# A change to a kernel

A Trainium2 kernel in raw Bass. Each change is traced through the code before it is run; then its result is given, and at the end why.

## The inputs

From the reference program:

~~~python
kernel_name = 'mk_gnn_preln_d4_gnn_r32_7e2ba3'
~~~

The reference program's inputs, by name, type and shape:

~~~text
x: float32 [3125, 128]
src: int32 [100000]
dst: int32 [100000]
edge_attr_16: float32 [100000, 16]
L0_gnn_Wl: float32 [128, 128]
L0_gnn_bl: float32 [128]
L0_gnn_Wr: float32 [128, 128]
L0_gnn_br: float32 [128]
L1_gnn_W: float32 [128, 128]
L1_gnn_a: float32 [4, 80]
L2_gnn_Ws: float32 [5, 128, 128]
L2_gnn_bs: float32 [5, 128]
L3_gnn_W: float32 [128, 128]
L3_gnn_b: float32 [128]
~~~

## The kernel

This version passes the check below. Parts that the changes do not touch are left out, as marked.

~~~python
import concourse.bass as bass
from concourse import mybir
from concourse.alu_op_type import AluOpType as ALU
from contextlib import ExitStack
import numpy as np
F32 = mybir.dt.float32
F16 = mybir.dt.float16
BF16 = mybir.dt.bfloat16
I32 = mybir.dt.int32
I16 = mybir.dt.int16
ACT = mybir.ActivationFunctionType
AX = mybir.AxisListType
P = 128
NODES = 3125
EDGES = 100000
D = 128
TILES = -(-NODES // P)
PAD_NODES = P * TILES
STEPS = -(-EDGES // P)
PAD_EDGES = P * STEPS
HEADS, HEAD_D, EDGE_F = 4, 32, 16
ROUNDS = 5
RING = 2
K = 17
CHUNKS = STEPS // K
LOOPS = CHUNKS // RING
assert K * CHUNKS == STEPS and LOOPS * RING == CHUNKS
KP = 3
KG = K - KP
PARTS = 3
HOT_TILES = 5
HOT_GROUPS = TILES // HOT_TILES
assert HOT_TILES * HOT_GROUPS == TILES
FETCHED = CHUNKS * KP
BIG = 3.4028234e38
# ... lines 36 to 39 left out
WIDE = D + HEADS
# ... lines 41 to 46 left out
P_SAGE, P_ATT, P_MAX, P_GCN_S, P_GCN_D = 0, 1, 2, 2 + ROUNDS, 3 + ROUNDS
J_L, J_R, J_WH, J_CONV, J_GCN = 0, 1, 2, 3, 3 + ROUNDS
class Steps:
    def __init__(self, eng, sem):
        self.eng, self.sem, self.n, self.at, self.outer = eng, sem, 0, None, []
    def __call__(self, ins):
        self.begin(ins)
        self.wait()
    def begin(self, ins):
        ins.then_inc(self.sem, 1)
        self.n += 1
    def wait(self):
        self.eng.wait_ge(self.sem, self.value())
# ... lines 60 to 68 left out
def build(nc, x, src, dst, edge_attr, Wl, Wr, W1, W2T, W3T, bl, br, b2, b3, att, out):
    es = ExitStack()
    with es:
        def sb(name, shape, dt=F32):
            return es.enter_context(nc.sbuf_tensor(name, shape, dt))
# ... lines 74 to 77 left out
        src_term_table = nc.dram_tensor("src_term_table", (PAD_NODES, HEADS), F32).ap()
# ... lines 79 to 84 left out
        X = sb("X", [P, TILES, D])
        H = sb("H", [P, TILES, D])
        R = sb("R", [P, TILES, D])
        U = sb("U", [P, TILES, D])
        V = sb("V", [P, TILES, D])
# ... lines 90 to 92 left out
        key = sb("key", [P, STEPS])
        dst_f = sb("dst_f", [P, STEPS])
        cont = [sb("cont_s", [P, STEPS]), sb("cont_d", [P, STEPS])]
        limit = sb("limit", [P, STEPS])
        sorted_sb = sb("sorted_sb", [P, STEPS, PAYLOAD])
        terms = sb("terms", [P, STEPS, HEADS])
        dst_hi, dst_lo = (terms[:].rearrange("p s h -> p (s h)")[:, h * STEPS:(h + 1) * STEPS] for h in range(2))
# ... lines 100 to 122 left out
        parts = take([TILES, PARTS, WIDE], BF16)
        fetched = take([KP, PARTS * WIDE])
        in_v = V[:].rearrange("p t d -> p (t d)").bitcast(BF16)
        HOT_SIZE = HOT_TILES * KP * P
        node_hot = [sb(f"node_hot{g}", [P, HOT_TILES, KP * P], BF16)[:] for g in range(2)] \
            + [in_v[:, g * HOT_SIZE:(g + 1) * HOT_SIZE].rearrange("p (t e) -> p t e", t=HOT_TILES)
               for g in range(HOT_GROUPS - 2)]
        ids_row = [sb(f"ids_row{s}", [P, KP * P], I16) for s in range(RING)]
        id_columns = sb("id_columns", [P, FETCHED])
        id_rows = sb("id_rows", [P, P], I16)
        node_id = sb("node_id", [P, TILES])
        gathered = [sb(f"gathered{s}", [P, K, WIDE]) for s in range(RING)]
        scanned = [sb(f"scanned{s}", [P, K, D]) for s in range(RING)]
        index_ring = [sb(f"index_ring{s}", [P, K], I32) for s in range(RING)]
        hi_hot = [scanned[s][:].rearrange("p k d -> p (k d)").bitcast(F16)[:, 0:K * P]
                  .rearrange("p (k n) -> p k n", k=K) for s in range(RING)]
        in_r = R[:].rearrange("p t d -> p (t d)").bitcast(F16)
# ... lines 140 to 153 left out
        place_products = gathered[0][:].rearrange("p k w -> p (k w)")[:, 0:K * TILES]\
            .rearrange("p (k t) -> p k t", k=K)
        attr_products = gathered[1][:].rearrange("p k w -> p (k w)")[:, 0:K * HEADS * EDGE_F]\
            .rearrange("p (k h f) -> p k h f", k=K, h=HEADS)
# ... lines 158 to 167 left out
        key0_i = [sb("key0_s", [P, 1], I32), sb("key0_d", [P, 1], I32)]
        key_before_f = sb("key_before_f", [P, 1])
        key_before_i = sb("key_before_i", [P, 1], I32)
# ... lines 171 to 174 left out
        tmp_1 = sb("tmp_1", [P, 1])
# ... lines 176 to 178 left out
        state = sb("state", [P, D])
        joined_T = sb("joined_T", [P, P + 1])
        fix_rows = sb("fix_rows", [P, D])
        logit = sb("logit", [P, K, HEADS])
        top = sb("top", [P, K])
        stat = sb("stat", [P, TILES])
# ... lines 185 to 190 stand in the diff
        bias_2 = sb("bias_2", [P, ROUNDS, D])
        att_w = sb("att_w", [P, HEADS, 2 * HEAD_D + EDGE_F])
        bank = [es.enter_context(nc.psum_tensor(f"bank{b}", [P, 512], F32)) for b in range(8)]
        delta_ps = bank[0][:, 0:TILES * (K + 1)].rearrange("p (t k) -> p t k", k=K + 1)
        place_ps = bank[1][:, 0:K * TILES].rearrange("p (k t) -> p k t", k=K)
        same_ps = [bank[3 + s][:, :].rearrange("p (j e) -> p j e", j=GROUP) for s in range(RING)]
# ... lines 197 to 237 left out
        key0_made = sem("key0_made")
# ... lines 239 to 243 left out
        gathering = sem("gathering")
# ... lines 245 to 272 left out
        src_terms_loaded = sem("src_terms_loaded")
        first_terms_read = sem("first_terms_read")
# ... lines 275 to 277 left out
        ids_stored = sem("ids_stored")
        parts_ready = sem("parts_ready")
        ids_loaded = [sem(f"ids_loaded{s}") for s in range(RING)]
        node_hot_made = sem("node_hot_made")
        node_hot_used = sem("node_hot_used")
# ... lines 283 to 292 left out
        chunk = lambda n: bass.ds(n * K, K)
        ID_SPANS = [(a, min(P, FETCHED - a)) for a in range(0, FETCHED, P)]
        @block.sync
        def _(sp):
# ... lines 297 to 300 left out
            with nc.allow_non_contiguous_dma(reason="one word of each partition"):
                sp.dma_start(key_before_i[1:P, :], per_edge(dst)[0:P - 1, STEPS - 1:STEPS]).then_inc(edges_loaded, 16)
            sp.dma_start(X[:], by_node(x)).then_inc(x_loaded, 16)
            for tile, a in ((w_l[:], Wl), (w_r[:], Wr), (w_1[:], W1), (w_3[:], W3T),
                            (w_2[:], W2T.rearrange("r i o -> i r o")),
                            (bias_l[:], bl.broadcast_to([P, D])), (bias_r[:], br.broadcast_to([P, D])),
                            (bias_3[:], b3.broadcast_to([P, D])),
                            (bias_2[:].rearrange("p r d -> p (r d)"), b2.broadcast_to([P, ROUNDS * D])),
                            (att_w[:].rearrange("p h a -> p (h a)"),
                             att.broadcast_to([P, HEADS * (2 * HEAD_D + EDGE_F)]))):
                sp.dma_start(tile, a).then_inc(weights_loaded, 16)
            sp.dma_start(src_term_at_start[0:PAD_EDGES, :].rearrange("(p s) h -> p (s h)", s=STEPS),
                         terms[:].rearrange("p s h -> p (s h)")).then_inc(zeros_stored, 16)
            for r in running:
                sp.dma_start(r[ZERO_ROW:ZERO_ROW + 1, :], terms[0:1, 0:D // HEADS, :].rearrange("p s h -> p (s h)"))\
                    .then_inc(zeros_stored, 16)
                sp.dma_start(r[SPARE:SCAN_ROWS, :], terms[:, 0:D // HEADS, :].rearrange("p s h -> p (s h)"))\
                    .then_inc(zeros_stored, 16)
            sp.sem_inc(payload_free, RING)
            with sp.Fori(0, LOOPS) as i:
# ... lines 321 to 327 left out
            def store_ids(order):
                for c, (a, m) in enumerate(ID_SPANS):
                    sp.wait_ge(id_rows_made, order * len(ID_SPANS) + c + 1)
                    sp.dma_start(fetched_ids[order][a:a + m, :], id_rows[0:m, :]).then_inc(ids_stored, 16)
            def store_ends(order):
                sp.wait_ge(ends_made, order + 1)
                with nc.allow_non_contiguous_dma(reason="a word of each node"):
                    sp.dma_start(by_node(end_table[order]), end[order][:].unsqueeze(2)).then_inc(ends_stored, 16)
            store_ends(0)
            def store_table(groups_before, rows):
                for g, (a, m) in enumerate(TILE_GROUPS):
                    sp.wait_ge(table_ready, groups_before + g + 1)
                    sp.dma_start(by_node(table)[:, a:a + m, :], rows[:, a:a + m, :]).then_inc(table_stored, 16)
            def store_running(pass_no, order):
                with sp.Fori(0, LOOPS) as i:
                    for s in range(RING):
                        n = i * RING + s + pass_no * CHUNKS
                        sp.wait_ge(chunk_scanned, n + 1)
                        sp.dma_start(running_pk[order][:, bass.ds((i * RING + s) * (K * D), K * D)],
                                     scanned[s][:].rearrange("p k d -> p (k d)")).then_inc(running_stored, 16)
                        sp.wait_ge(running_stored, (n + 1) * 16)
                        sp.sem_inc(scan_slot_free, 1)
            sp.sem_inc(scan_slot_free, RING)
            store_ids(0)
            store_table(0, H)
            store_running(P_SAGE, 0)
            sp.wait_ge(src_terms_ready, 1)
            with nc.allow_non_contiguous_dma(reason="four words of each node"):
                sp.dma_start(by_node(src_term_table), src_term[:]).then_inc(src_terms_stored, 16)
                sp.dma_start(by_node(wide_table)[:, :, 0:D], U[:]).then_inc(wide_stored, 16)
                sp.dma_start(by_node(wide_table)[:, :, D:WIDE], dst_term[:]).then_inc(wide_stored, 16)
            store_ends(1)
            store_ids(1)
            sp.wait_ge(src_terms_scattered, 16 * TILES)
            sp.dma_start(terms[:].rearrange("p s h -> p (s h)"),
                         src_term_at_start[0:PAD_EDGES, :].rearrange("(p s) h -> p (s h)", s=STEPS))\
                .then_inc(src_terms_loaded, 16)
            store_running(P_ATT, 0)
            store_table(NTG, U)
            with sp.Fori(0, ROUNDS - 1) as r:
                store_running(r + P_MAX, 1)
                store_table((r + 2) * NTG, U)
            store_running(P_MAX + ROUNDS - 1, 1)
            store_table((ROUNDS + 1) * NTG, H)
            store_running(P_GCN_S, 0)
            store_running(P_GCN_D, 1)
            sp.wait_ge(out_ready, 1)
            sp.dma_start(by_node(out), X[:]).then_inc(out_stored, 16)
            sp.wait_ge(out_stored, 16)
            sp.wait_ge(zeros_stored, 16 * 5)
            sp.wait_ge(table_stored, 16 * NTG * (ROUNDS + 2))
        @block.gpsimd
        def _(pool):
            pool.iota(iota_i[:], pattern=[[1, P]], base=0, channel_multiplier=0).then_inc(iota_made, 1)
            pool.iota(row_i[:], pattern=[[0, 1]], base=0, channel_multiplier=1).then_inc(iota_made, 1)
            def gather(out_, table_, index, done):
                pool.indirect_dma_start(out=out_, out_offset=None, in_=table_,
                                        in_offset=bass.IndirectOffsetOnAxis(ap=index, axis=0)).then_inc(done, 16)
            def scatter(table_, index, rows, done):
                pool.indirect_dma_start(out=table_, out_offset=bass.IndirectOffsetOnAxis(ap=index, axis=0),
                                        in_=rows, in_offset=None).then_inc(done, 16)
            with pool.Fori(0, LOOPS) as i:
# ... lines 390 to 395 left out
            def read_first_ends(order):
                pool.wait_ge(ends_stored, 16 * (order + 1))
                pool.wait_ge(key0_made, order + 1)
                gather(end_of_first[order][:], end_table[order], key0_i[order][:], first_ends_read)
            def gather_edges(pass_no, order, table_, width):
                with pool.Fori(0, LOOPS) as i:
                    for s in range(RING):
                        n = i * RING + s + pass_no * CHUNKS
                        pool.wait_ge(rows_free, n + 1)
                        pool.tensor_copy(index_ring[s][:], ids[order][:, chunk(i * RING + s)]).then_inc(index_copied, 1)
                        pool.wait_ge(index_copied, n + 1)
                        pool.sem_inc(gathering, 1)
                        for k in range(KG):
                            gather(gathered[s][:, k, 0:width], table_, index_ring[s][:, k:k + 1], rows_gathered[s])
            def read_nodes(pass_no, order):
                pool.wait_ge(scan_slot_free, (pass_no + 1) * CHUNKS + RING)
                pool.sem_inc(gathering, 1)
                gather(fix_rows[:], running[order], fix_row[order][:], fix_read)
                pool.wait_ge(fix_made, pass_no + 1)
                pool.sem_inc(gathering, 1)
                scatter(running[order], fix_row[order][:], fix_rows[:], fix_written)
                pool.wait_ge(fix_written, (pass_no + 1) * 16)
                pool.sem_inc(gathering, 1)
                for g, (a, m) in enumerate(TILE_GROUPS):
                    for t in range(a, a + m):
                        gather(R[:, t, :], running[order], last_row[order][:, t:t + 1], nodes_read[g])
            pool.wait_ge(zeros_stored, 16 * 5)
            read_first_ends(0)
# ... lines 424 to 436 stand in the diff
            pool.wait_ge(table_stored, 16 * NTG * 2)
            with pool.Fori(0, ROUNDS - 1) as r:
                gather_edges(r + P_MAX, 1, table, D)
                read_nodes(r + P_MAX, 1)
                pool.wait_ge(table_stored, r * (16 * NTG) + 16 * NTG * 3)
            gather_edges(P_MAX + ROUNDS - 1, 1, table, D)
            read_nodes(P_MAX + ROUNDS - 1, 1)
            pool.wait_ge(table_stored, 16 * NTG * (ROUNDS + 2))
            gather_edges(P_GCN_S, 0, table, D)
            read_nodes(P_GCN_S, 0)
            gather_edges(P_GCN_D, 1, table, D)
            read_nodes(P_GCN_D, 1)
        @block.tensor
        def _(pe):
            def count_begin(order):
                nc.tensor.matmul(count_ps[order], zeros_b[:], zeros_b[:, 0:TILES], start=True, stop=False)
            def count_chunk(order, m, s, his, los):
                pe.wait_ge(count_hot_made, m + 1 + order * CHUNKS)
# ... lines 455 to 463 left out
            with pe.Fori(0, LOOPS) as i:
# ... lines 465 to 467 left out
            def offsets(n):
                pe.wait_ge(totals_made, n)
                nc.tensor.matmul(offset_ps, later[:], tmp_1[:], start=True, stop=True).then_inc(offsets_made, 1)
            offsets(1)
            pe.sem_inc(group_placed, RING)
            with pe.Fori(0, LOOPS) as i:
# ... lines 474 to 515 left out
            def transpose_ids(order):
                for c, (a, m) in enumerate(ID_SPANS):
                    pe.wait_ge(id_columns_made, order * len(ID_SPANS) + c + 1)
                    nc.tensor.transpose(id_rows_ps[0:m, :], id_columns[:, a:a + m], ident[:]).then_inc(id_rows_T_made, 1)
            def fetch(pass_no, width, beside=None):
                def body(i, s):
                    n = i * RING + s + pass_no * CHUNKS
                    pe.wait_ge(fetched_copied, n + 1)
                    for g in range(HOT_GROUPS):
                        pe.wait_ge(node_hot_made, n * HOT_GROUPS + g + 1)
                        for b in range(HOT_TILES):
                            t = g * HOT_TILES + b
                            for j in range(KP):
                                last = nc.tensor.matmul(fetched_ps[s][j][:, 0:PARTS * width],
                                                        node_hot[g][:, b, j * P:(j + 1) * P], parts[:, t, :, 0:width],
                                                        start=t == 0, stop=t == TILES - 1)
                        last.then_inc(node_hot_used, 1)
                if beside:
                    pe.wait_ge(parts_ready, pass_no + 1)
                    for s in range(RING):
                        body(0, s)
                    with pe.Fori(0, LOOPS - 1) as i:
# ... lines 538 to 540 left out
                    for s in range(RING):
                        beside((LOOPS - 1) * RING + s, s)
                    return
                with pe.Fori(0, LOOPS) as i:
                    pe.wait_ge(parts_ready, pass_no + 1)
                    for s in range(RING):
                        body(i, s)
            pe.sem_inc(node_hot_used, HOT_GROUPS)
# ... lines 549 to 573 left out
            def join(pass_no):
                pe.wait_ge(state_ready, pass_no + 1)
                nc.tensor.transpose(state_T_ps, state[:], ident[:]).then_inc(state_T_made, 1)
                pe.wait_ge(joined_T_made, pass_no + 1)
                nc.tensor.transpose(joined_ps, joined_T[:, 0:P], ident[:]).then_inc(joined_made, 1)
            inputs = lambda n: (lambda g: pe.wait_ge(product_input, n) if g == 0 else None)
            pe.wait_ge(weights_loaded, 160)
            product(J_L, H, w_l[:], inputs(1))
            count_begin(1)
# ... lines 583 to 592 stand in the diff
            product(J_CONV, H, w_2[:, 0, :], inputs(4))
            with pe.Fori(0, ROUNDS - 1) as r:
                fetch(r + P_MAX, D)
                join(r + P_MAX)
                product(r + J_CONV + 1, R, w_2[:, bass.ds(r + 1, 1), :].rearrange("p a o -> p (a o)"),
                        lambda g: pe.wait_ge(silu_made, r * NTG + g + 1))
            for pass_no in (P_MAX + ROUNDS - 1, P_GCN_S, P_GCN_D):
                fetch(pass_no, D)
                join(pass_no)
            product(J_GCN, R, w_3[:], inputs(5))
        @block.scalar
        def _(act):
            act.wait_ge(constants_made, 1)
            act.sem_inc(hot_T_copied, RING)
            with act.Fori(0, LOOPS) as i:
# ... lines 608 to 623 left out
                    act.wait_ge(product_made, job * NTG + max(g - RING + 1, 0))
                nc.scalar.activation(hT[g % RING][:, 0:m, :], hT_ps[g % RING][:, 0:m, :], ACT.Copy)\
                    .then_inc(tiles_T_copied, 1)
            def product(job):
                for g in range(NTG):
                    transposed(job, g)
# ... lines 630 to 642 stand in the diff
                    act.wait_ge(node_hot_used, n * HOT_GROUPS + 2 * HOT_GROUPS)
                    act.wait_ge(fetched_summed, n + 1)
                    for j in range(KP):
                        last = nc.scalar.activation(fetched[:, j, 0:PARTS * width], fetched_ps[s][j][:, 0:PARTS * width],
# ... lines 647 to 653 stand in the diff
                with act.Fori(0, LOOPS - 1) as i:
                    for s in range(RING):
# ... lines 656 to 676 stand in the diff
                        act.wait_ge(nodes_read[g], r * (16 * m) + 16 * m * (P_MAX + 1))
# ... lines 678 to 687 stand in the diff
            nc.scalar.activation(U[:], U[:], ACT.Gelu).then_inc(gelu_made, 1)
        @block.vector
        def _(dve):
            v = nc.vector
            step = Steps(dve, vec)
            tiles = lambda a: a[:].unsqueeze(2).broadcast_to([P, TILES, D])
            step(v.memset(terms[:], 0.0))
            step(v.memset(key_before_i[:], -1))
# ... lines 696 to 707 left out
            step(v.tensor_scalar(ident[:], iota[:], row[:], None, ALU.is_equal))
            step(v.tensor_scalar(ident_b[:], iota[:], row[:], None, ALU.is_equal))
# ... lines 710 to 712 left out
            def split(ids_i, ids_f, hi, lo):
                step(v.tensor_copy(ids_f[:], ids_i[:]))
                step(v.tensor_scalar(sorted_sb[:, :, 0].bitcast(I32), ids_f[:], 1.0 / TILES, -0.48, ALU.mult, ALU.add))
                step(v.tensor_copy(hi[:, 0:STEPS], sorted_sb[:, :, 0].bitcast(I32)))
                step(v.scalar_tensor_tensor(out=lo[:, 0:STEPS], in0=hi[:, 0:STEPS], scalar=-float(TILES), in1=ids_f[:],
                                            op0=ALU.mult, op1=ALU.add))
            split(src_i, key, src_hi, src_lo)
            def one_hot(hot, width, value, n):
                return v.tensor_tensor(hot, iota[:, 0:width].unsqueeze(1).broadcast_to([P, K, width]),
                                       value[:, chunk(n)].unsqueeze(2).broadcast_to([P, K, width]), ALU.is_equal)
            with dve.Fori(0, LOOPS) as i:
# ... lines 724 to 729 left out
            split(dst_i, dst_f, dst_hi, dst_lo)
            def bounds(order):
                step(v.tensor_tensor_scan(end[order][:], ones[:, 0:TILES], degree[order][:], 0.0, ALU.mult, ALU.add))
                step(v.tensor_copy(tmp_1[:], end[order][:, TILES - 1:TILES]))
                dve.sem_inc(totals_made, 1)
                dve.wait_ge(offsets_made, order + 1)
                step(v.tensor_copy(tmp_2[:], offset_ps))
                step(v.tensor_scalar(end[order][:], end[order][:], tmp_2[:], None, ALU.add))
                step(v.tensor_tensor(start[order][:], end[order][:], degree[order][:], ALU.subtract))
                step(v.tensor_scalar(has_edges[order][:], degree[order][:], 0.0, None, ALU.is_gt))
                step(v.tensor_scalar(tmp_t[:], end[order][:], -1.0 - ZERO_ROW, None, ALU.add))
                step(v.tensor_tensor(tmp_t[:], tmp_t[:], has_edges[order][:], ALU.mult))
                step(v.tensor_scalar(last_row[order][:], tmp_t[:], float(ZERO_ROW), None, ALU.add))
                dve.sem_inc(ends_made, 1)
            dve.wait_ge(counted, 1)
            step(v.tensor_copy(degree[0][:], count_ps[0]))
            bounds(0)
            step(v.tensor_scalar(tmp_1[:], row[:], float(TILES), float(PAD_EDGES), ALU.mult, ALU.add))
            step(v.tensor_scalar(spare_row[:], iota[:, 0:TILES], tmp_1[:], None, ALU.add))
            step(v.tensor_tensor(tmp_t[:], start[0][:], spare_row[:], ALU.subtract))
            step(v.tensor_tensor(tmp_t[:], tmp_t[:], has_edges[0][:], ALU.mult))
# ... lines 751 to 761 left out
            with dve.Fori(0, LOOPS) as i:
                step.enter(i, 9 * RING)
                for s in range(RING):
# ... lines 765 to 767 left out
                    step(v.tensor_tensor_scan(place_tables[s][:].rearrange("p t k -> p (t k)"),
                                              not_first[:].rearrange("p t k -> p (t k)"),
                                              bank[0][:, 0:TILES * (K + 1)], 0.0, ALU.mult, ALU.add))
                    step(v.tensor_copy(place_next[:], place_tables[s][:, :, K]))
                    step(v.tensor_copy(place_parts[s][:, 0], place_tables[s][:]))
                    step(v.tensor_tensor(place_parts[s][:, 1], place_tables[s][:], place_parts[s][:, 0], ALU.subtract))
# ... lines 774 to 784 left out
                    v.tensor_copy(payload[s][:, :, 1], key[:, chunk(n)])
                    for g, (a, m) in enumerate(STEP_GROUPS):
# ... lines 787 to 789 left out
                        v.tensor_tensor(same_hi[r][:, 0:m, :], same_ps[r][:, 0:m, :],
                                        later[:].unsqueeze(1).broadcast_to([P, m, P]), ALU.mult)\
                            .then_inc(same_masked, 1)
                    dve.wait_ge(group_placed, n * NSG + NSG + RING)
                    step(v.tensor_tensor(place_products, place_ps, lo_hot[s], ALU.mult))
                    dve.sem_inc(places_read, 1)
                    step(v.tensor_reduce(place_sums[:], place_products, AX.X, ALU.add))
                    step(v.tensor_scalar(index_ring[s][:], place_sums[:], float(HALF), None, ALU.add))
                    dve.sem_inc(payload_made, 1)
                step.leave(LOOPS)
            def normalise(n):
                step(v.tensor_reduce(stat[:], X[:], AX.X, ALU.add))
                step(v.tensor_scalar(stat[:], stat[:], 1.0 / D, None, ALU.mult))
                step(v.tensor_tensor(H[:], X[:], tiles(stat), ALU.subtract))
                step(v.tensor_tensor(V[:], H[:], H[:], ALU.mult))
                step(v.tensor_reduce(stat[:], V[:], AX.X, ALU.add))
                step(v.tensor_scalar(stat[:], stat[:], 1.0 / D, 1e-5, ALU.mult, ALU.add))
                dve.sem_inc(squares_summed, 1)
                dve.wait_ge(roots_made, n)
                step(v.reciprocal(stat[:], stat2[:]))
                step(v.scalar_tensor_tensor(out=H[:], in0=H[:], scalar=0.0, in1=tiles(stat), op0=ALU.max, op1=ALU.mult))
            def read_product(job, add):
                for g, (a, m) in enumerate(TILE_GROUPS):
                    dve.wait_ge(product_made, job * NTG + g + 1)
                    to, got = U[:, a:a + m, :], prod_ps[g % RING][:, 0:m, :]
# ... lines 815 to 822 left out
            bias = lambda b: (lambda a, m: b.unsqueeze(1).broadcast_to([P, m, D]))
# ... lines 824 to 827 left out
            def node_rows_of_steps(order):
                step(v.tensor_copy(id_columns[:].rearrange("p (c j) -> p c j", j=KP),
                                   ids[order][:].rearrange("p (c k) -> p c k", k=K)[:, :, KG:K]))
                for c, (a, m) in enumerate(ID_SPANS):
                    n = order * len(ID_SPANS) + c
                    dve.sem_inc(id_columns_made, 1)
                    dve.wait_ge(id_rows_T_made, n + 1)
                    if n:
                        dve.wait_ge(ids_stored, 16 * n)
                    step(v.tensor_copy(id_rows[0:m, :], id_rows_ps[0:m, :]))
                    dve.sem_inc(id_rows_made, 1)
            def make_parts(pieces):
                for a, rows, rest in pieces:
                    part = lambda c: parts[:, :, c, a:a + rows.shape[-1]]
                    step(v.tensor_copy(part(0), rows))
                    step(v.tensor_tensor(rest, rows, part(0), ALU.subtract))
                    step(v.tensor_copy(part(1), rest))
                    step(v.tensor_tensor(rest, rest, part(1), ALU.subtract))
                    step(v.tensor_copy(part(2), rest))
                dve.sem_inc(parts_ready, 1)
            def runs(order, before):
                v.tensor_tensor(cont[order][:, 1:], key[:, 1:], key[:, 0:STEPS - 1], ALU.is_equal)
                v.tensor_tensor(cont[order][:, 0:1], key[:, 0:1], before, ALU.is_equal)
                step(v.tensor_copy(key0_i[order][:], key[:, 0:1]))
            def fixes(order):
                dve.wait_ge(first_ends_read, 16 * (order + 1))
                step(v.tensor_scalar(tmp_1[:], row[:], float(STEPS), float(STEPS), ALU.mult, ALU.add))
                step(v.tensor_tensor(tmp_2[:], end_of_first[order][:], tmp_1[:], ALU.is_le))
                step(v.tensor_tensor(tmp_2[:], tmp_2[:], cont[order][:, 0:1], ALU.mult))
                step(v.tensor_scalar(tmp_1[:], row[:], float(SPARE), None, ALU.add))
                step(v.scalar_tensor_tensor(out=tmp_3[:], in0=end_of_first[order][:], scalar=-1.0,
                                            in1=tmp_1[:], op0=ALU.add, op1=ALU.subtract))
                step(v.tensor_tensor(tmp_3[:], tmp_3[:], tmp_2[:], ALU.mult))
                step(v.tensor_tensor(fix_row[order][:], tmp_3[:], tmp_1[:], ALU.add))
                step(v.tensor_reduce(tmp_1[:], cont[order][:], AX.X, ALU.min))
                step(v.tensor_scalar(diag[:], ident[:], tmp_1[:], None, ALU.mult))
# ... lines 864 to 866 left out
                if order:
                    step(v.tensor_scalar(unbroken_limit[:], unbroken[1][:], -0.5, None, ALU.add))
                    step(v.tensor_scalar(unbroken_limit[:], unbroken_limit[:], BIG, 2.0, ALU.mult, ALU.mult))
            dve.wait_ge(sorted_loaded, 32)
            step(v.tensor_copy(dst_i[:], sorted_sb[:, :, 0]))
            dve.sem_inc(rows_free, RING)
            step(v.tensor_copy(key[:], sorted_sb[:, :, 1]))
            runs(0, key_before_f[:])
# ... lines 875 to 917 stand in the diff
                    dve.wait_ge(fetched_copied, n + 1 + RING)
                    rows = gathered[s][:, KG:K, 0:width]
                    part = lambda c: fetched[:, :, c * width:(c + 1) * width]
                    step(v.tensor_tensor(rows, part(0), part(1), ALU.add))
                    step(v.tensor_tensor(rows, rows, part(2), ALU.add))
                    dve.sem_inc(fetched_summed, 1)
                    if beside:
# ... lines 925 to 932 stand in the diff
                        step.wait()
# ... lines 934 to 947 stand in the diff
                    for s in range(RING):
                        body(i, s, True)
                    step.leave(LOOPS - 1)
                for s in range(RING):
                    body(LOOPS - 1, s, False)
                step.wait()
                dve.sem_inc(state_ready, 1)
                dve.wait_ge(state_T_made, pass_no + 1)
                across = unbroken[order] if op == ALU.add else unbroken_limit
                step(v.tensor_tensor_scan(joined_T[:, 1:], across[:], state_T_ps, neutral, reset, op))
                dve.sem_inc(joined_T_made, 1)
                dve.wait_ge(joined_made, pass_no + 1)
                dve.wait_ge(fix_read, (pass_no + 1) * 16)
                step(v.tensor_tensor(fix_rows[:], fix_rows[:], joined_ps, op))
                dve.sem_inc(fix_made, 1)
            def nodes(pass_no):
# ... lines 964 to 972 stand in the diff
            step(v.tensor_tensor(R[:], R[:], tiles(tmp_t), ALU.mult))
            dve.sem_inc(product_input, 1)
            drained(read_product(J_R, lambda a, m: U[:, a:a + m, :]))
            product_done(J_R)
            step(v.tensor_scalar(U[:], U[:], 0.0, None, ALU.max))
            step(v.tensor_tensor(V[:], U[:], U[:], ALU.mult))
            step(v.tensor_reduce(stat[:], V[:], AX.X, ALU.add))
# ... lines 980 to 982 left out
            step(v.reciprocal(stat[:], stat[:]))
            step(v.tensor_tensor(U[:], U[:], tiles(stat), ALU.mult))
            step(v.tensor_tensor(X[:], X[:], U[:], ALU.add))
# ... lines 986 to 988 left out
            product_done(J_WH)
            for term, a0 in ((dst_term, HEAD_D), (src_term, 0)):
                for h in range(HEADS):
                    step(v.tensor_tensor(V[:, :, h * HEAD_D:(h + 1) * HEAD_D], U[:, :, h * HEAD_D:(h + 1) * HEAD_D],
                                         att_w[:, h, a0:a0 + HEAD_D].unsqueeze(1).broadcast_to([P, TILES, HEAD_D]),
# ... lines 994 to 1010 stand in the diff
            scan_edges(P_ATT, 0, ALU.add, cont[0], attention)
            nodes(P_ATT)
            step(v.tensor_scalar(V[:], R[:], 0.0, None, ALU.min))
            dve.sem_inc(elu_input, 1)
            dve.wait_ge(elu_exp, 1)
            step(v.tensor_scalar(V[:], V[:], -1.0, None, ALU.add))
            step(v.scalar_tensor_tensor(out=R[:], in0=R[:], scalar=0.0, in1=V[:], op0=ALU.max, op1=ALU.add))
# ... lines 1018 to 1043 stand in the diff
            scan_edges(P_GCN_D, 1, ALU.add, cont[1])
            nodes(P_GCN_D)
            step(v.tensor_tensor(R[:], R[:], U[:], ALU.add))
            step(v.tensor_tensor(stat[:], degree[0][:], degree[1][:], ALU.add))
            step(v.tensor_scalar(stat[:], stat[:], 1.0, None, ALU.max))
            dve.sem_inc(squares_summed, 1)
            dve.wait_ge(roots_made, 6)
            step(v.reciprocal(stat[:], stat2[:]))
            step(v.tensor_tensor(R[:], R[:], tiles(stat), ALU.mult))
# ... lines 1053 to 1055 left out
            step(v.tensor_tensor(U[:], U[:], H[:], ALU.add))
            dve.sem_inc(gelu_input, 1)
            dve.wait_ge(gelu_made, 1)
            step(v.tensor_tensor(X[:], X[:], U[:], ALU.add))
# ... lines 1060 to 1062 left out
def kernel(**inputs):
# ... lines 1064 to 1067 left out
    def padded(values, rows, fill):
        more = np.full((rows - values.shape[0],) + values.shape[1:], fill, values.dtype)
# ... lines 1070 to 1088 left out
~~~

## The check

Each version is built for the chip and then run in the instruction-level simulator with its race detector on. The run must end, and the outputs must be finite and agree with the reference within bounds. A version can fail by a data race, a semaphore race, a deadlock, NaN or inf, wrong values, a read of memory that it has not written, or a refusal by the build. The simulator fills memory that was never written with NaN and refuses most reads of bytes that still belong to an earlier tile.

## Change 1, to the kernel above

~~~diff
--- before.py
+++ after.py
@@ -185,6 +185,7 @@
         stat2 = sb("stat2", [P, TILES])
         dst_term = sb("dst_term", [P, TILES, HEADS])
         src_term = sb("src_term", [P, TILES, HEADS])
+        first_terms = sb("first_terms", [P, HEADS])
         w_l, w_r, w_1, w_3 = (sb(n, [P, D]) for n in ("w_l", "w_r", "w_1", "w_3"))
         w_2 = sb("w_2", [P, ROUNDS, D])
         bias_l, bias_r, bias_3 = (sb(n, [P, D]) for n in ("bias_l", "bias_r", "bias_3"))
@@ -424,13 +425,13 @@
             pool.wait_ge(table_stored, 16 * NTG)
             gather_edges(P_SAGE, 0, table, D)
             read_nodes(P_SAGE, 0)
+            read_first_ends(1)
             pool.wait_ge(src_terms_ready, 1)
             for t in range(TILES):
                 scatter(src_term_at_start, start_row[:, t:t + 1], src_term[:, t, :], src_terms_scattered)
             pool.wait_ge(src_terms_stored, 16)
-            pool.wait_ge(src_terms_loaded, 16)
-            gather(terms[:, 0, :], src_term_table, key0_i[0][:], first_terms_read)
-            read_first_ends(1)
+            pool.sem_inc(gathering, 1)
+            gather(first_terms[:], src_term_table, key0_i[0][:], first_terms_read)
             pool.wait_ge(wide_stored, 32)
             gather_edges(P_ATT, 0, wide_table, WIDE)
             read_nodes(P_ATT, 0)
@@ -583,10 +584,10 @@
             fetch(P_SAGE, D, lambda m, s: count_chunk(1, m, s, dhi_hot, dlo_hot))
             count_end(1)
             join(P_SAGE)
+            offsets(2)
+            transpose_ids(1)
             product(J_R, R, w_r[:], inputs(2))
             product(J_WH, H, w_1[:], inputs(3))
-            offsets(2)
-            transpose_ids(1)
             spread_unbroken(1)
             fetch(P_ATT, WIDE)
             join(P_ATT)
@@ -630,13 +631,10 @@
             def root(n):
                 act.wait_ge(squares_summed, n)
                 nc.scalar.activation(stat2[:], stat[:], ACT.Sqrt).then_inc(roots_made, 1)
-            def load_ids(pass_no, order, m, s):
+            def load_ids(order, m, s):
                 act.dma_start(ids_row[s][:], fetched_ids[order].rearrange("(a c) p -> a (c p)", a=1)
                               [:, bass.ds(m * (KP * P), KP * P)].broadcast_to([P, KP * P])).then_inc(ids_loaded[s], 16)
-            def copy_fetched(pass_no, order, width, attend=False):
-                act.wait_ge(ids_stored, 16 * len(ID_SPANS) * (order + 1))
-                for s in range(RING):
-                    load_ids(pass_no, order, s, s)
+            def copy_fetched(pass_no, order, width, next_order, attend=False):
                 def body(i, s, ahead):
                     m = i * RING + s
                     n = m + pass_no * CHUNKS
@@ -647,7 +645,7 @@
                                                     ACT.Copy)
                     last.then_inc(fetched_copied, 1)
                     if ahead:
-                        load_ids(pass_no, order, m + RING, s)
+                        load_ids(order, m + RING, s)
                     if attend:
                         act.wait_ge(logits_shifted, m + 1)
                         nc.scalar.activation(logit[:], logit[:], ACT.Exp).then_inc(exps_made, 1)
@@ -656,21 +654,27 @@
                         body(i, s, True)
                 for s in range(RING):
                     body(LOOPS - 1, s, False)
+                    if next_order is not None:
+                        load_ids(next_order, s, s)
             act.sem_inc(fetched_copied, RING)
             root(1)
             product(J_L)
-            copy_fetched(P_SAGE, 0, D)
+            act.wait_ge(ids_stored, 16 * len(ID_SPANS))
+            for s in range(RING):
+                load_ids(0, s, s)
+            copy_fetched(P_SAGE, 0, D, 0)
             product(J_R)
             root(2)
             root(3)
             product(J_WH)
-            copy_fetched(P_ATT, 0, WIDE, attend=True)
+            act.wait_ge(ids_stored, 16 * len(ID_SPANS) * 2)
+            copy_fetched(P_ATT, 0, WIDE, 1, attend=True)
             act.wait_ge(elu_input, 1)
             nc.scalar.activation(V[:], V[:], ACT.Exp).then_inc(elu_exp, 1)
             root(4)
             product(J_CONV)
             with act.Fori(0, ROUNDS - 1) as r:
-                copy_fetched(r + P_MAX, 1, D)
+                copy_fetched(r + P_MAX, 1, D, 1)
                 for g in range(NTG + 1):
                     if g < NTG:
                         a, m = TILE_GROUPS[g]
@@ -678,10 +682,10 @@
                         nc.scalar.activation(R[:, a:a + m, :], R[:, a:a + m, :], ACT.Silu).then_inc(silu_made, 1)
                     if g >= 1:
                         transposed(r + J_CONV + 1, g - 1)
-            copy_fetched(P_MAX + ROUNDS - 1, 1, D)
+            copy_fetched(P_MAX + ROUNDS - 1, 1, D, 0)
             root(5)
-            copy_fetched(P_GCN_S, 0, D)
-            copy_fetched(P_GCN_D, 1, D)
+            copy_fetched(P_GCN_S, 0, D, 1)
+            copy_fetched(P_GCN_D, 1, D, None)
             root(6)
             product(J_GCN)
             act.wait_ge(gelu_input, 1)
@@ -875,43 +879,52 @@
             dve.sem_inc(key0_made, 1)
             node_rows_of_steps(0)
             step(v.tensor_scalar(node_id[:], spare_row[:], -float(PAD_EDGES), None, ALU.add))
-            make_parts([(0, H[:], V[:])])
+            make_parts([(0, H[:], R[:])])
             fixes(0)
             drained(read_product(J_L, bias(bias_l[:])))
             product_done(J_L)
             step(v.tensor_tensor(U[:], U[:], bias_r[:].unsqueeze(1).broadcast_to([P, TILES, D]), ALU.add))
-            def attention(n, s):
+            def attention(n, s, fill):
                 over = lambda a: a[:].unsqueeze(2).broadcast_to([P, K, HEADS])
-                step(v.tensor_tensor(logit[:], gathered[s][:, :, D:WIDE], terms[:, chunk(n), :], ALU.add))
-                step(v.scalar_tensor_tensor(out=logit[:], in0=logit[:], scalar=0.2, in1=logit[:], op0=ALU.mult, op1=ALU.max))
-                step(v.tensor_reduce(top[:], logit[:], AX.X, ALU.max))
-                step(v.tensor_tensor(logit[:], logit[:], over(top), ALU.subtract))
+                def filled(ins):
+                    step.begin(ins)
+                    fill(1)
+                    step.wait()
+                filled(v.tensor_tensor(logit[:], gathered[s][:, :, D:WIDE], terms[:, chunk(n), :], ALU.add))
+                filled(v.scalar_tensor_tensor(out=logit[:], in0=logit[:], scalar=0.2, in1=logit[:],
+                                              op0=ALU.mult, op1=ALU.max))
+                filled(v.tensor_reduce(top[:], logit[:], AX.X, ALU.max))
+                filled(v.tensor_tensor(logit[:], logit[:], over(top), ALU.subtract))
                 dve.sem_inc(logits_shifted, 1)
+                fill(2)
                 dve.wait_ge(exps_made, n + 1)
-                step(v.tensor_reduce(top[:], logit[:], AX.X, ALU.add))
-                step(v.reciprocal(top[:], top[:]))
-                step(v.tensor_tensor(logit[:], logit[:], over(top), ALU.mult))
-                step(v.tensor_tensor(scanned[s][:].rearrange("p k (h e) -> p k h e", h=HEADS),
-                                     gathered[s][:, :, 0:D].rearrange("p k (h e) -> p k h e", h=HEADS),
-                                     logit[:].unsqueeze(3).broadcast_to([P, K, HEADS, HEAD_D]), ALU.mult))
+                filled(v.tensor_reduce(top[:], logit[:], AX.X, ALU.add))
+                filled(v.reciprocal(top[:], top[:]))
+                filled(v.tensor_tensor(logit[:], logit[:], over(top), ALU.mult))
+                filled(v.tensor_tensor(scanned[s][:].rearrange("p k (h e) -> p k h e", h=HEADS),
+                                       gathered[s][:, :, 0:D].rearrange("p k (h e) -> p k h e", h=HEADS),
+                                       logit[:].unsqueeze(3).broadcast_to([P, K, HEADS, HEAD_D]), ALU.mult))
             def count_dst(m, s):
                 dve.wait_ge(count_hot_used, m + 1 + CHUNKS)
                 one_hot(dhi_hot[s], P, dst_hi, m)
                 one_hot(dlo_hot[s], TILES, dst_lo, m).then_inc(count_hot_made, 1)
+            def hots(pass_no, i, s, rows):
+                n = i * RING + s + pass_no * CHUNKS
+                for t in rows:
+                    g, b = divmod(t, HOT_TILES)
+                    if t == 0:
+                        dve.wait_ge(ids_loaded[s], (i + 1) * 16 + pass_no * (16 * LOOPS))
+                    if b == 0:
+                        dve.wait_ge(node_hot_used, n * HOT_GROUPS + g + 1)
+                    made = v.tensor_scalar(node_hot[g][:, b, :], ids_row[s][:], node_id[:, t:t + 1], None, ALU.is_equal)
+                    if b == HOT_TILES - 1:
+                        made.then_inc(node_hot_made, 1)
+            def first_hots(pass_no):
+                hots(pass_no, 0, 0, range(TILES))
             def scan_edges(pass_no, order, op, gate, message=None, beside=None):
                 reset, neutral = (ALU.mult, 0.0) if op == ALU.add else (ALU.min, -BIG)
                 width = WIDE if message else D
-                def node_hots(i, s, rows):
-                    n = i * RING + s + pass_no * CHUNKS
-                    for t in rows:
-                        g, b = divmod(t, HOT_TILES)
-                        if t == 0:
-                            dve.wait_ge(ids_loaded[s], (i + 1) * 16 + pass_no * (16 * LOOPS))
-                        if b == 0:
-                            dve.wait_ge(node_hot_used, n * HOT_GROUPS + g + 1)
-                        made = v.tensor_scalar(node_hot[g][:, b, :], ids_row[s][:], node_id[:, t:t + 1], None, ALU.is_equal)
-                        if b == HOT_TILES - 1:
-                            made.then_inc(node_hot_made, 1)
+                node_hots = lambda i, s, rows: hots(pass_no, i, s, rows)
                 def body(i, s, ahead):
                     m = i * RING + s
                     n = m + pass_no * CHUNKS
@@ -925,8 +938,16 @@
                         beside(m, s)
                     dve.wait_ge(rows_gathered[s], (i + 1) * (16 * KG) + pass_no * (16 * KG * LOOPS))
                     dve.wait_ge(scan_slot_free, n + 1)
+                    hots_made = 0
+                    def fill(rows):
+                        nonlocal hots_made
+                        upto = min(hots_made + rows, TILES)
+                        if ahead:
+                            node_hots(i + 1, s, range(hots_made, upto))
+                        hots_made = upto
                     if message:
-                        message(m, s)
+                        message(m, s, fill)
+                    rest = TILES - hots_made
                     for k in range(K):
                         before = scanned[s][:, k - 1, :] if k else state[:]
                         row = (scanned if message else gathered)[s][:, k, 0:D]
@@ -934,14 +955,13 @@
                         step.begin(v.scalar_tensor_tensor(out=scanned[s][:, k, :], in0=before,
                                                           scalar=gate[:, bass.ds(m * K + k, 1)], in1=row,
                                                           op0=reset, op1=op))
-                        if ahead:
-                            node_hots(i + 1, s, range(TILES * k // K, TILES * (k + 1) // K))
+                        fill(rest * (k + 1) // K - rest * k // K)
                     step.wait()
                     dve.sem_inc(chunk_scanned, 1)
                     dve.sem_inc(rows_free, 1)
                     step.begin(v.tensor_copy(state[:], scanned[s][:, K - 1, :]))
                 step.begin(v.memset(state[:], neutral))
-                for s in range(RING):
+                for s in range(1, RING):
                     node_hots(0, s, range(TILES))
                 with dve.Fori(0, LOOPS - 1) as i:
                     step.enter(i, RING * (K + 3 + (8 if message else 0)))
@@ -964,9 +984,18 @@
                 for g, (a, m) in enumerate(TILE_GROUPS):
                     dve.wait_ge(nodes_read[g], 16 * m * (pass_no + 1))
             dve.sem_inc(fetched_summed, 1)
+            first_hots(P_SAGE)
             scan_edges(P_SAGE, 0, ALU.add, cont[0], beside=count_dst)
             dve.wait_ge(counted, 2)
             step(v.tensor_copy(degree[1][:], count_ps[1]))
+            bounds(1)
+            step(v.tensor_copy(key[:], dst_f[:]))
+            step(v.tensor_copy(tmp_1[:], key_before_i[:]))
+            runs(1, tmp_1[:])
+            dve.sem_inc(key0_made, 1)
+            step(v.tensor_scalar(limit[:], cont[1][:], -0.5, None, ALU.add))
+            step(v.tensor_scalar(limit[:], limit[:], BIG, 2.0, ALU.mult, ALU.mult))
+            node_rows_of_steps(1)
             nodes(P_SAGE)
             step(v.tensor_scalar(tmp_t[:], degree[0][:], 1.0, None, ALU.max))
             step(v.reciprocal(tmp_t[:], tmp_t[:]))
@@ -994,17 +1023,12 @@
                                          ALU.mult))
                 step(v.tensor_reduce(term[:], V[:].rearrange("p t (h e) -> p t h e", h=HEADS), AX.X, ALU.add))
             dve.sem_inc(src_terms_ready, 1)
-            bounds(1)
-            step(v.tensor_copy(key[:], dst_f[:]))
-            step(v.tensor_copy(tmp_1[:], key_before_i[:]))
-            runs(1, tmp_1[:])
-            dve.sem_inc(key0_made, 1)
-            step(v.tensor_scalar(limit[:], cont[1][:], -0.5, None, ALU.add))
-            step(v.tensor_scalar(limit[:], limit[:], BIG, 2.0, ALU.mult, ALU.mult))
-            node_rows_of_steps(1)
-            make_parts([(0, U[:], V[:]), (D, dst_term[:], V[:, :, 0:HEADS])])
+            first_hots(P_ATT)
+            make_parts([(0, U[:], R[:]), (D, dst_term[:], R[:, :, 0:HEADS])])
             fixes(1)
             dve.wait_ge(first_terms_read, 16)
+            dve.wait_ge(src_terms_loaded, 16)
+            step(v.tensor_copy(terms[:, 0, :], first_terms[:]))
             for h in range(HEADS):
                 step(v.tensor_tensor_scan(terms[:, :, h], cont[0][:], terms[:, :, h], 0.0, ALU.mult, ALU.add))
             step(v.tensor_tensor(terms[:], terms[:], sorted_sb[:, :, 2:PAYLOAD], ALU.add))
@@ -1018,26 +1042,30 @@
             step(v.tensor_tensor(X[:], X[:], R[:], ALU.add))
             normalise(4)
             dve.sem_inc(product_input, 1)
+            first_hots(P_MAX)
             for g in read_product(J_CONV, bias(bias_2[:, 0, :])):
                 dve.wait_ge(product_read, J_CONV * NTG + g + 1)
                 dve.sem_inc(table_ready, 1)
-            make_parts([(0, U[:], V[:])])
+            make_parts([(0, U[:], R[:])])
             with dve.Fori(0, ROUNDS - 1) as r:
                 step.enter(r, 1 + CHUNKS * (K + 3) + 2 + 5)
                 scan_edges(r + P_MAX, 1, ALU.max, limit)
+                first_hots(r + P_MAX + 1)
                 for g in read_product(r + J_CONV + 1,
                                       lambda a, m: bias_2[:, bass.ds(r + 1, 1), :].broadcast_to([P, m, D])):
                     dve.wait_ge(product_read, (r + J_CONV + 1) * NTG + g + 1)
                     dve.sem_inc(table_ready, 1)
-                make_parts([(0, U[:], V[:])])
+                make_parts([(0, U[:], R[:])])
                 step.leave(ROUNDS - 1)
             scan_edges(P_MAX + ROUNDS - 1, 1, ALU.max, limit)
             nodes(P_MAX + ROUNDS - 1)
             step(v.tensor_tensor(X[:], X[:], R[:], ALU.add))
             normalise(5)
             dve.sem_inc(table_ready, NTG)
-            make_parts([(0, H[:], V[:])])
+            first_hots(P_GCN_S)
+            make_parts([(0, H[:], R[:])])
             scan_edges(P_GCN_S, 0, ALU.add, cont[0])
+            first_hots(P_GCN_D)
             nodes(P_GCN_S)
             step(v.tensor_copy(U[:], R[:]))
             dve.sem_inc(parts_ready, 1)
~~~

### Trace

1. Hunks in order.
- New SBUF `first_terms` [P, 4] F32, 16 bytes per partition.
- Pool: `read_first_ends(1)` moves before `wait_ge(src_terms_ready, 1)`. The first-terms gather now targets `first_terms`, and its wait on `src_terms_loaded` goes.
- PE: `offsets(2)` and `transpose_ids(1)` move before products J_R and J_WH.
- ACT: `load_ids` loses `pass_no`. The two opening loads of each pass after P_SAGE move to the end of the pass before it. `ids_stored` waits are at 16*spans before P_SAGE and at 32*spans before P_ATT.
- DVE: `make_parts` scratch goes from V to R. `attention` takes `fill`. `hots`/`first_hots` build slot 0's first one-hots before the pass. `scan_edges` builds only slot 1 at its head.
- DVE: `bounds(1)`, the key copy, `runs(1)`, `limit` and `node_rows_of_steps(1)` move from after `dve.sem_inc(src_terms_ready, 1)` to before `nodes(P_SAGE)`. `terms[:, 0, :]` is copied from `first_terms`.
- The sync block has no hunk.

2. Sizes. STEPS = ceil(100000/128) = 782, K = 17, CHUNKS = 46, LOOPS = 23, RING = 2. TILES = 25, HOT_TILES = 5, HOT_GROUPS = 5. FETCHED = 46*3 = 138, so ID_SPANS = [(0,128), (128,10)], two spans.

3. `first_terms`: is it written before it is read? Pool gathers into it with `first_terms_read` += 16. DVE runs `dve.wait_ge(first_terms_read, 16)`, then `src_terms_loaded` 16, then `step(v.tensor_copy(terms[:, 0, :], first_terms[:]))`. Both DMAs have their full 16, which the Trainium skill's DMA page gives as the sign that all data has landed. All 128 rows come from the gather. The operands are plain fp32 SBUF ones, legal on VectorE.

4. Scratch in R: do the hot tiles in V survive `make_parts`? `node_hot` groups 2 to 4 live in V: 3*1920 = 5760 bf16 elements out of 6400. With `rest` in R, `first_hots` before `make_parts` is not overwritten. At P_ATT, R was last an input of product J_R, and `product_made` for J_R was waited for by `read_product` before that point. In the P_MAX rounds R is silu'd by ACT and transposed by PE; `read_product` of that job ends before `make_parts`. R is free there.

5. ids_row counts. In pass p, trip i, the DVE wait is (i+1)*16 + p*16*23. For P_ATT slot 0, i=0: 384. P_SAGE gives 23 loads = 368: two-step accounting is one opening load plus 22 `ahead` loads. The new load after `body(22, 0, False)` is the 24th, 384. Before it, ACT waits `node_hot_used` at n*5+10, which with the initial 5 means that all five groups of chunk n are consumed, so DVE has read `ids_row[s]`. A middle trip, i=10, waits for the 11th load of its pass, issued in body(9). The last trip, i=22, waits for the 23rd. P_GCN_D has `None`, no surplus load.

6. node_hot_used in `first_hots(P_ATT)`: n = 46, g = 0..4, waits 231..235. After P_SAGE the PE has given 5+230 = 235. This is met without work from P_ATT. For `scan_edges`, slot 1 follows with n = 47, g = 0 waiting for 236, which needs PE's `fetch` of chunk 46. That runs on `parts_ready`, which `make_parts` has already incremented. No cycle here.

7. `attention` with `fill`: each `filled` begins one counted step, emits uncounted hots, then waits. There are 8 counted steps, matching `8 if message else 0`. Fills are 4*1 + 2 + 4*1 = 10 tiles, `rest` = 15, and the 17 steps add 15*17//17 = 15. For k = 0 the share is 15//17 = 0, for k = 8 it is 7-7 = 0, for k = 16 it is 15-14 = 1. The total is 25.

8. The moved DVE block. Is each wait inside it met by something that does not itself need DVE further on? `bounds(1)`: `dve.wait_ge(offsets_made, 2)`. PE reaches `offsets(2)` straight after `join(P_SAGE)`, whose inputs `scan_edges` has provided. `totals_made` 2 comes from DVE just before. This is met.

9. `node_rows_of_steps(1)`, c = 0: n = 2. `id_columns_made` becomes 3; PE's `transpose_ids(1)` waits for 1*2+0+1 = 3, then gives `id_rows_T_made` 3. DVE then waits `ids_stored` for 16*2 = 32. `store_ids(0)` gives 2*16 = 32, long before. DVE copies to `id_rows` and sets `id_rows_made` to 3.

10. c = 1: n = 3. `id_columns_made` 4, PE transposes, `id_rows_T_made` 4. Then `if n: dve.wait_ge(ids_stored, 16 * n)` asks for 48. The third increment is the first DMA of `store_ids(1)`. Where is that on the sync queue? Its order is `store_running(P_SAGE, 0)`, `sp.wait_ge(src_terms_ready, 1)`, three table stores, `store_ends(1)`, `store_ids(1)`. So SP must pass `src_terms_ready` >= 1 first.

11. Who increments `src_terms_ready`? `dve.sem_inc(src_terms_ready, 1)`, after the attention terms from product J_WH, which now stands after the moved block and after `nodes(P_SAGE)`. DVE is held at `ids_stored` >= 48 with the value 32; SP is held at `src_terms_ready` >= 1 with the value 0. In the old order DVE signalled first and then ran this block, so SP moved on. Now it is a closed cycle of two. Nothing else printed increments `ids_stored`: only `store_ids` does, and only on SP.

12. Could an engine beside them free it? Pool waits in `read_first_ends(1)` for `ends_stored` 32, which SP's `store_ends(1)` supplies, behind the same wait. PE waits for `product_input` 2 from DVE, and ACT waits for the same work. All stop.

13. Could something fail earlier? Before this point the changed work is `make_parts` into R, `first_hots(P_SAGE)` and the early ids loads, closed by steps 4 to 6. `key` is rewritten after the P_SAGE scan, which reads `cont[0]`, not `key`. `count_hot` work is finished by `wait_ge(counted, 2)`. Banks of `offset_ps` and `id_rows_ps` stand in left-out lines; the handshakes printed alternate PE write and DVE read in that stretch.

14. Weighing: the cycle is fixed by program order, with two spans, on every schedule, right after the P_SAGE scan. Other places closed. The forecast is a hang, with DVE at `ids_stored` 48 and SP at `src_terms_ready` 1.

Verdict before the run: it deadlocks (chance of passing: 3 in 100).

### Result

The version deadlocked.

~~~text
DeadlockException: Deadlock detected!
simulate(): machine quiescent with 6 timeline(s) still parked — deadlock:
  Core 0: SP waits for DVE, DVE waits for SP.
  The program has branches, so an instruction said to be still to come may never run.
  Core 0: SP is stuck at I-145 (DMACopy, kernel.py:357): src_terms_ready (Sem172) is 0 and must be >= 1. DVE I-6185 (EventSemaphore, just before kernel.py:919) would add 1, but comes 51 instructions after I-6083, where DVE is stuck.
  Core 0: DVE is stuck at I-6083 (TensorCopy, kernel.py:841): ids_stored (Sem180) is 32 and must be >= 48. SP I-151 (DMACopy, kernel.py:332) would add 16, but comes 4 instructions after I-145, where SP is stuck; 1 more instruction would add to it.
  Core 0: ACT is stuck at I-4402 (EventSemaphore, just before kernel.py:626): tiles_T_made (Sem162) is 7 and must be >= 8. PE I-2784 (Matmult, kernel.py:559) would add 1, but comes 4 instructions after I-2780, where PE is stuck; 34 more instructions would add to it.
  Core 0: PL is stuck at I-746 (EventSemaphore, just before kernel.py:385): ends_stored (Sem132) is 16 and must be >= 32. SP I-149 (DMACopy, kernel.py:336) would add 16, but comes 3 instructions after I-145, where SP is stuck.
  Core 0: PE is stuck at I-2780 (EventSemaphore, just before kernel.py:559): product_input (Sem161) is 1 and must be >= 2. DVE I-6099 (EventSemaphore, just before kernel.py:819) would add 1, but comes 8 instructions after I-6083, where DVE is stuck; 3 more instructions would add to it.
~~~

## Trying a fix

Steps 10 and 11 found this: DVE needs `ids_stored` 48 and holds 32; SP, stuck at `src_terms_ready` 0, has `store_ids(1)` behind that wait. ACT, Pool and PE only follow. SP must store the ends and ids before waiting for the terms, as DVE now produces them.

~~~diff
--- before.py
+++ after.py
@@ -353,4 +353,6 @@
             store_table(0, H)
             store_running(P_SAGE, 0)
+            store_ends(1)
+            store_ids(1)
             sp.wait_ge(src_terms_ready, 1)
             with nc.allow_non_contiguous_dma(reason="four words of each node"):
@@ -358,6 +360,4 @@
                 sp.dma_start(by_node(wide_table)[:, :, 0:D], U[:]).then_inc(wide_stored, 16)
                 sp.dma_start(by_node(wide_table)[:, :, D:WIDE], dst_term[:]).then_inc(wide_stored, 16)
-            store_ends(1)
-            store_ids(1)
             sp.wait_ge(src_terms_scattered, 16 * TILES)
             sp.dma_start(terms[:].rearrange("p s h -> p (s h)"),
~~~

SP now waits for `ends_made` 2 and `id_rows_made` 3 and 4, which DVE gives before `src_terms_ready`. The first ids store raises `ids_stored` to 48, and `ends_stored` 32 frees Pool. Every count keeps its total. The main risk is a fault that the hang hid: a PSUM bank in a left-out line, scratch in R, or the early one-hots in V. The printed handshakes order these, so a pass is likelier. Chance of passing: 84 in 100.

The patched version passed the check.

The run confirms that the hang is gone and that no second fault stood behind it in the simulator; the patched version was not run on a chip. The patch cures the fault and adds no new wait: two calls change place, and every moved DVE line, the early one-hots and `first_terms` stay. It gives up none of the change. By the printed lines only `store_ids(1)` had to move to open the cycle: `store_ends(1)` feeds Pool's `read_first_ends(1)`, and no printed wait of DVE before `src_terms_ready` depends on that, so "must store the ends" asked for more than the fault did. The doubt about PSUM banks in left-out lines was a guess, and the pass raises no objection there.

## Why change 1 failed

The deciding rule is in the code: SP and DVE each execute their waits in program order, and no other printed line adds to either semaphore. Before the change DVE signalled the terms first and ran the block after, and that order protected the same SP lines. A chip would hang too (not run); the Trainium skill's page on debugging hangs names an unsatisfiable set of semaphore waits as a usual cause.

The trace in hindsight. Steps 10 and 11 decided it, and the message bears them out. The recount agrees: 782 steps, 46 chunks, two spans, n = 3, waits 231 to 235 against 235, and 10 filled tiles plus 15.

Step 12 is confirmed for Pool and PE. ACT is parked on `tiles_T_made`, which PE owes, so it depends on DVE only indirectly.

The patched version keeps `first_terms`, the R scratch and the early one-hots, and the simulator raised no objection to them.

To carry over. When a block with semaphore waits is moved ahead of a signal on one engine, find the engine that feeds each wait in the block and check that its queue does not wait for that same signal first, directly or through a further engine. Run the block's loop to its last trip, because here only the second span reached past the count already given.
